# A change to a kernel

A Trainium2 kernel in raw Bass. Each change is traced through the code before it is run; then its result is given, and at the end why.

## The inputs

From the reference program:

~~~python
kernel_name = 'mk_recurrent_d2_jaxref_r8_cf61c7'
~~~

The reference program's inputs, by name, type and shape:

~~~text
L0_attn_x: float32 [1, 1024, 512]
L0_attn_Wqk_w: float32 [128, 512]
L0_attn_Wqk_b: float32 [128]
L0_attn_Wv_w: float32 [64, 512]
L0_attn_Wv_b: float32 [64]
L0_attn_Wo_w: float32 [512, 64]
L0_attn_Wo_b: float32 [512]
L0_ffn_W_base: float32 [512, 512]
L0_ffn_b_base: float32 [512]
L0_ffn_W_router: float32 [8, 512]
L0_ffn_A: float32 [8, 16, 512]
L0_ffn_B: float32 [8, 512, 16]
L1_attn_Wq: float32 [4096, 512]
L1_attn_Wk: float32 [1024, 512]
L1_attn_Wv: float32 [1024, 512]
L1_attn_Wo: float32 [512, 4096]
L1_attn_q_norm_w: float32 [128]
L1_attn_k_norm_w: float32 [128]
L1_ffn_w_up_codes: int32 [704512]
L1_ffn_w_up_absmax: float32 [11008]
L1_ffn_b_up: float32 [1376]
L1_ffn_w_up_lora_a: float32 [512, 16]
L1_ffn_w_up_lora_b: float32 [16, 1376]
L1_ffn_w_down_codes: int32 [704512]
L1_ffn_w_down_absmax: float32 [11008]
L1_ffn_b_down: float32 [512]
L1_ffn_w_down_lora_a: float32 [1376, 16]
L1_ffn_w_down_lora_b: float32 [16, 512]
~~~

## The kernel

This version passes the check below. Parts that the changes do not touch are left out, as marked.

~~~python
import math
import numpy as np
import concourse.bass as bass
from concourse import mybir
from contextlib import ExitStack
F32 = mybir.dt.float32
F32R = mybir.dt.float32r
I32 = mybir.dt.int32
ALU = mybir.AluOpType
ACT = mybir.ActivationFunctionType
AX = mybir.AxisListType
P = 128
TOK, D = 1024, 512
NT, KT = TOK // P, D // P
H0, E0 = 8, 8
NEXP, RANK0 = 8, 16
HKV, GRP, HD = 8, 4, 128
# ... lines 18 to 21 left out
WBASE_H, WBASE_L = 4096, 6144
NVAR = 256
WVAR_H, WVAR_L = 8192, 9216
# ... lines 25 to 31 stand in the diff
KTR = 12288
VN = 14336
PT = 16384
# ... lines 35 to 55 left out
R_BV, R_BO, R_BB = 0, 64, 64 + D
NROWS = 64 + 2 * D
# ... lines 58 to 65 left out
def _cut(src, hi, lo, n, step):
    return [(src + a, hi + a, lo + a, min(step, n - a)) for a in range(0, n, step)]
L0_CHUNKS = (_cut(0, WQK_H, WQK_L, 2048, RAWC) + _cut(2048, WVAR_H, WVAR_L, KT * NVAR, 512)
             + _cut(3072, WBASE_H, WBASE_L, 2048, RAWC) + _cut(5120, WEXP_H, WEXP_L, 512, 512)
# ... lines 70 to 72 left out
QL1 = NL0
QFF = QL1 + 8 * HKV
FF_CHUNKS = ([(True, 0, LA_H, LA_L, 512, P)]
             + [(False, u * 1024 + a, FW[u] + a, FW[u] + 1024 + a, 512, P) for u in (0, 1) for a in (0, 512)]
             + [(True, 512 + a, LB_H + a, LB_L + a, 704, RANK1) for a in (0, 704)]
             + [(True, 1920 + a, DLA_H + a, DLA_L + a, 704, P) for a in (0, 704)]
             + [(True, 3328, DLB_H, DLB_L, 512, RANK1)])
# ... lines 80 to 85 stand in the diff
    nk = i + 1
    group = {a: [kb for kb in range(nk) if 3 - (nk - 1 - kb) * 4 // nk == a] for a in range(4)}
    s1, s2 = n + 1 < STEPS, n + 2 < STEPS
    seq = []
    def put(*names, when=True):
# ... lines 91 to 118 stand in the diff
T_LN0, T_QK, T_VAR, T_HW, T_ATT = 0, 8, 16, 24, 32
T_LN1 = T_ATT + 2 * H0 * NT
T_PRO = T_LN1 + NT
T_BASE = T_PRO + 6
S_ATT, S_PRO = NT, NT + 2 * H0 * 4
# ... lines 124 to 126 left out
PV_BASE = 2 * H0 * NT
OT_BASE = 2
EX_PRO = 2 * H0 * 4
EX_BASE = EX_PRO + 4
P_PER, V_PER = 56, 3
def _tables():
    t, s, w, pv = T_BASE, S_BASE, W_BASE, PV_BASE
    at = {}
# ... lines 135 to 149 left out
        for kb in range(n % NT + 1):
# ... lines 151 to 155 left out
def w1_place(c):
    return (c * 768, 768) if c < 4 else (WOUT + (c - 4) * 512, 512)
def at(g, i, name):
    if isinstance(g, int):
        return AT[8 * g + i, name]
    return g * (AT[8 + i, name] - AT[i, name]) + AT[i, name]
def hold(eng, sem, value, passed):
    eng.wait_ge(sem, value)
    if not isinstance(value, int):
        eng.sem_inc(passed, 1)
class Tally:
    def __init__(self, eng, sem, passed):
        self.eng, self.sem, self.passed, self.base, self.n = eng, sem, passed, 0, 0
# ... lines 169 to 171 left out
    def settle(self):
        hold(self.eng, self.sem, self.base + self.n, self.passed)
    def link(self, ins):
        self.done(ins)
        self.settle()
# ... lines 177 to 190 left out
        t.base, t.n = 0, s + (HKV - 1) * t.per
    for i in range(1, NT):
        slot(HKV - 1, i)
def program(nc, x, w0, w1, codes, absmax, lora, consts, rows, rel, out):
    with ExitStack() as ctx:
        def sb(name, shape, dt=F32):
            return ctx.enter_context(nc.sbuf_tensor(name, shape, dt))
        def sem(name):
            return ctx.enter_context(nc.semaphore(name))
# ... lines 200 to 203 left out
        G = sb("G", [P, NT * D])
# ... lines 205 to 207 left out
        QN = sb("QN", [P, 5 * HD])
# ... lines 209 to 227 left out
        LA = DQ[:, :, :].rearrange("p a n -> p (a n)")
        HN = LA[:, 0:1024]
        VN0 = LA[:, 1024:1536]
        ROWS = LA[:, 1536:1536 + NROWS]
        PBF = PB[:, :, :, :].rearrange("p a b n -> p (a b n)")
        XS = [PBF[:, t * D:(t + 1) * D] for t in range(4)]
        XN = [PBF[:, (4 + t) * D:(5 + t) * D] for t in range(4)]
        TMP = [PBF[:, (8 + t) * D:(9 + t) * D] for t in range(6)]
# ... lines 236 to 238 left out
        S = [ctx.enter_context(nc.psum_tensor(f"S{k}", [P, 1024], F32)) for k in range(2)]
        T = [ctx.enter_context(nc.psum_tensor(f"T{k}", [P, 512], F32)) for k in range(2)]
        VB = ctx.enter_context(nc.psum_tensor("VB", [P, 512], F32))
        WB = ctx.enter_context(nc.psum_tensor("WB", [P, 512], F32))
        in_const = sem("in_const")
        in_rows = sem("in_rows")
        in_x = [sem(f"in_x{k}") for k in range(4)]
# ... lines 246 to 253 left out
        t_full = sem("t_full")
        t_act = sem("t_act")
        t_free = sem("t_free")
        s_full = sem("s_full")
        s_free = sem("s_free")
        w_full = sem("w_full")
        w_free = sem("w_free")
# ... lines 261 to 266 left out
        w_high = sem("w_high")
        split = sem("split")
        vpad_ready = sem("vpad_ready")
        v_split = sem("v_split")
        squares = sem("squares")
        inv_ready = sem("inv_ready")
        qk_ready = sem("qk_ready")
# ... lines 274 to 279 stand in the diff
        hw_ready = sem("hw_ready")
        y_ready = sem("y_ready")
        y_tanh = sem("y_tanh")
# ... lines 283 to 295 left out
        a_chain = sem("a_chain")
        v_chain = sem("v_chain")
        p_chain = sem("p_chain")
# ... lines 299 to 304 stand in the diff
            return R[0:p, off:off + n].bitcast(F32)
        @block.sync
        def _(sp):
            sp.dma_start(C[:, :], consts).then_inc(in_const, 16)
            for t in range(4):
                sp.dma_start(XS[t], x[t * P:(t + 1) * P, :]).then_inc(in_x[t], 16)
            def raw(q, src, rows_=P):
                if q >= 2:
                    sp.wait_ge(split, q - 1)
                n = src.shape[-1]
                sp.dma_start(RAW[0:rows_, q % 2, 0:n], src).then_inc(in_raw[q % 2], 16)
            for q in range(2):
                src, _, _, n = L0_CHUNKS[q]
                raw(q, w0[:, src:src + n])
            sp.dma_start(ROWS, rows).then_inc(in_rows, 16)
            for t in range(4, NT):
                sp.wait_ge(xn_ready, t - 3)
                sp.dma_start(XS[t % 4], x[t * P:(t + 1) * P, :]).then_inc(in_x[t % 4], 16)
                if t >= 5:
                    src, _, _, n = L0_CHUNKS[t - 3]
                    raw(t - 3, w0[:, src:src + n])
            for q in range(5, NL0):
                src, _, _, n = L0_CHUNKS[q]
                raw(q, w0[:, src:src + n])
# ... lines 329 to 335 stand in the diff
                    sp.wait_ge(split, g * 8 + q - 1)
                    sp.dma_start(RAW[:, q % 2, 0:n], w1[bass.ds(g * P, P), a:a + n]).then_inc(in_raw[q % 2], 16)
            sp.wait_ge(t_full, T_ATT + (2 * H0 - 1) * NT)
            for t in range(4):
                sp.dma_start(XS[t], x[t * P:(t + 1) * P, :]).then_inc(in_x[t], 16)
            w1_chunk(0, 0)
            w1_chunk(0, 1)
            for t in range(NT):
                sp.wait_ge(x1_ready, t + 1)
                sp.dma_start(x1_dram[t * P:(t + 1) * P, :], XS[t % 4]).then_inc(out_x1[t % 4], 16)
                if t + 4 < NT:
# ... lines 347 to 354 stand in the diff
            def load_codes(g, i):
                if isinstance(g, int):
                    cc = (8 * g + i) // 4
                    if cc:
                        sp.wait_ge(dq_selected, cc)
                    else:
                        sp.wait_ge(xn_ready, 2 * NT)
                        sp.wait_ge(t_free, T_LN1 + NT)
                    sp.dma_start(CODES, codes[cc * P:(cc + 1) * P, :]).then_inc(in_codes, 16)
                else:
                    sp.wait_ge(dq_selected, g * 2 + i // 4)
                    sp.dma_start(CODES, codes[bass.ds(g * (2 * P) + i // 4 * P, P), :]).then_inc(in_codes, 16)
            def slot(g, i):
# ... lines 368 to 375 stand in the diff
                        w1_chunk(g + 1, 2)
                        w1_chunk(g + 1, 3)
# ... lines 378 to 386 stand in the diff
                    for q in {5: (0, 1), 6: (2, 3, 4), 7: (5, 6)}[i]:
                        ff_chunk(q)
                if jj == 0 and not (isinstance(g, int) and 8 * g + i == 0):
# ... lines 390 to 401 left out
            sp.wait_ge(t_full, AT[STEPS - 1, "last"] + 1)
# ... lines 403 to 423 left out
        def _(pool):
# ... lines 425 to 427 left out
            def low_half(q, hi, lo, n, np_=P):
                hold(pool, w_high, q + 1, p_passed)
                e.tensor_tensor(r(lo, n, np_), RAW[0:np_, q % 2, 0:n], rf(hi, n, np_), ALU.subtract).then_inc(split, 1)
            def rstd(t):
                k = t % 2
                hold(pool, var_ready, t + 1, p_passed)
                ch.link(e.tensor_scalar(VE[:, k:k + 1], MV[:, k, 1:2], 1.0, LN_EPS, ALU.mult, ALU.add))
                e.tensor_tensor(RSTD[:, k:k + 1], VE[:, k:k + 1], C[:, C_EXP:C_EXP + 1], ALU.pow).then_inc(rstd_ready, 1)
            def divide(m, a, L, count, scale):
                k = m % 2 * 4 + a
                hold(pool, exp_done, count, p_passed)
                ch.link(e.tensor_tensor(RI[:, k:k + 1], SM[:, k:k + 1], C[:, C_EXP + 5:C_EXP + 6], ALU.pow))
                e.tensor_scalar(PB[:, m % 2, a, 0:L], PB[:, m % 2, a, 0:L], RI[:, k:k + 1], scale,
                                ALU.mult, ALU.mult).then_inc(probs_ready, 1)
            def inverse_rms(g, m, count):
                k = m % 2
                hold(pool, squares, count, p_passed)
                ch.link(e.tensor_scalar(SQB[:, k, :], SQ[:, k, :], 1.0 / HD, RMS_EPS, ALU.mult, ALU.add))
                ch.link(e.tensor_tensor(SQC[:, k, :], SQB[:, k, :], C[:, C_EXP:C_EXP + 5], ALU.pow))
                e.tensor_tensor(INV[:, k, :], SQC[:, k, :], C[:, bass.ds(g * 5 + C_ISL, 5)], ALU.mult)\
                    .then_inc(inv_ready, 1)
# ... lines 449 to 478 stand in the diff
                divide(0, a, P, EX_PRO + a + 1, 1.0)
            def slot(g, i):
# ... lines 481 to 483 left out
                for it in slot_items(known if isinstance(g, int) else i):
                    if it == "V":
                        b = i % NT
                        if i < 2:
                            hold(pool, t_act, T_PRO + 3 * i + 1, p_passed)
                        if i >= 2:
                            hold(pool, t_act, at(g, i - 2, "PKV") + 1, p_passed)
                        elif i == 1:
                            hold(pool, t_act, g * 60 + (AT[NT - 1, "PKV"] - 60 + 1), p_passed)
# ... lines 493 to 510 left out
            for u in range(2, 2 * FT):
                hold(pool, fw_high, u - 1, p_passed)
                k = FW[u % 3]
                src = PBF[:, u % 2 * 1024:(u % 2 + 1) * 1024]
                e.tensor_tensor(r(k + 1024, 1024), src, rf(k, 1024), ALU.subtract).then_inc(fw_split, 1)
        @block.scalar
        def _(act):
            e = nc.scalar
            act.wait_ge(in_const, 16)
            def high_xt(k, t):
                act.wait_ge(t_full, k + 1)
                e.activation(XT[:, 0, :, t * P:(t + 1) * P], T[k % 2][:, :].rearrange("p (k n) -> p k n", k=KT),
                             ACT.Copy).then_inc(t_act, 1)
            def high_half(q, hi, n, np_=P, count=None):
                act.wait_ge(in_raw[q % 2], 16 * (q // 2 + 1) if count is None else count)
                e.activation(r(hi, n, np_), RAW[0:np_, q % 2, 0:n], ACT.Copy).then_inc(w_high, 1)
# ... lines 527 to 531 left out
            for u in range(8):
                blk = u // 2
                k = T_QK + u
                act.wait_ge(t_full, k + 1)
                if u >= 2:
                    act.wait_ge(t_free, k - 1)
                e.activation(TMP[u % 2], T[k % 2][:, :], ACT.Identity, bias=C[:, C_BQK + blk:C_BQK + blk + 1])\
                    .then_inc(t_act, 1)
            for t in range(NT):
                k = T_VAR + t
                act.wait_ge(t_full, k + 1)
# ... lines 543 to 545 left out
            for t in range(NT):
                k = T_HW + t
                act.wait_ge(t_full, k + 1)
# ... lines 549 to 551 left out
                if t >= 1:
                    act.wait_ge(y_ready, t)
# ... lines 554 to 557 left out
            act.wait_ge(y_ready, NT)
            act.wait_ge(gate_done, NT - 2)
            e.activation(TMP[2 + (NT - 1) % 2], G[:, (NT - 1) * D:NT * D], ACT.Tanh, scale=0.5).then_inc(y_tanh, 1)
            def high_pt(k, c):
                act.wait_ge(t_full, k + 1)
# ... lines 563 to 566 left out
                return T[k % 2]
            def exp0(n, a):
                u = n * 4 + a
# ... lines 570 to 576 stand in the diff
                             accum_out=SM[:, k:k + 1]).then_inc(exp_done, 1)
            for a in range(4):
                exp0(0, a)
            for n in range(2 * H0):
                for kb in range(NT):
                    c = n * NT + kb
                    k = T_ATT + c
                    act.wait_ge(t_full, k + 1)
# ... lines 585 to 599 stand in the diff
                    e.activation(JUNK[:, m % 2 * 5 + a, :], WB[:, a * HD:(a + 1) * HD], ACT.Square,
                                 accum_out=SQ[:, m % 2, a:a + 1]).then_inc(squares, 1)
                return k
            def squares_k(m, tcount, tk):
                act.wait_ge(t_full, tcount)
                e.activation(JUNK[:, m % 2 * 5 + 4, :], tk[:, 0:HD], ACT.Square, accum_out=SQ[:, m % 2, 4:5]).then_inc(squares, 1)
                e.activation(VS[:, m % 4, :], tk[:, HD:2 * HD], ACT.Copy).then_inc(t_act, 1)
            def high_qk(m, tq, tk, bq, bk):
                act.wait_ge(t_full, tq)
                e.activation(r(QT + m % 2 * 1024, 512), bq[:, :], ACT.Copy, scale=QKW[:, 0:1]).then_inc(t_act, 1)
                act.wait_ge(t_full, tk)
                e.activation(r(KTR + m % NT * P, P), bk[:, 0:P], ACT.Copy, scale=QKW[:, 1:2]).then_inc(t_act, 1)
            def exp1(m, a, L, count):
                act.wait_ge(s_free, count)
# ... lines 614 to 638 left out
            def slot(g, i):
# ... lines 640 to 642 left out
                for it in slot_items(known):
                    if it[0] == "T":
                        kb = it[1]
                        c = at(g, i, ("PV", kb))
                        act.wait_ge(t_full, at(g, i, it) + 1)
# ... lines 648 to 650 left out
                    elif it[0] == "EX":
                        exp1(i + 1, it[1], L, at(g, i, ("S", it[1])) + (1 - S_PRO))
                    elif it == "PQ":
                        sum_squares(i + 2, at(g, i, "PQ") + 1, None)
                    elif it == "PKV":
                        squares_k(i + 2, at(g, i, "PKV") + 1, T[AT[known, "PKV"] % 2])
                    elif it == "QK":
                        high_qk(i + 2, at(g, i, "QT") + 1, at(g, i, "KT") + 1,
                                T[AT[known, "QT"] % 2], T[AT[known, "KT"] % 2])
                    elif it == "E":
                        act.wait_ge(pv_done, at(g, i, ("PV", i % NT)) + 1)
                        e.activation(r(OT + i % 2 * 1024, 512), VB[:, :], ACT.Copy).then_inc(ot_high, 1)
                    elif it[0] == "CH":
                        c = it[1]
# ... lines 665 to 673 stand in the diff
                    elif it == "DA":
                        lines(g, i, 0)
                    elif it == "DB":
                        lines(g, i, 1)
            slots(act, [], slot)
            def high_xla(tg):
                k = T_END + tg * (FT + 1)
                act.wait_ge(t_full, k + 1)
# ... lines 682 to 688 left out
            act.wait_ge(w_full, W_END)
# ... lines 690 to 692 left out
            for tg in range(2):
                k = T_END + tg * (FT + 1)
                for j in range(FT):
                    u = tg * FT + j
                    kk = k + 1 + j
                    act.wait_ge(t_full, kk + 1)
                    if u >= 2:
                        act.wait_ge(t_free, T_END + (u - 2) // FT * (FT + 1) + (u - 2) % FT + 2)
# ... lines 701 to 708 left out
                for tt in range(4):
                    act.wait_ge(y_ready, NT + tg * 4 + tt + 1)
                    e.activation(DQ[:, tt, 0:D], PBF[:, Y_AT[tt] * D:(Y_AT[tt] + 1) * D], ACT.Tanh, scale=0.5)\
                        .then_inc(y_tanh, 1)
        @block.vector
        def _(dve):
# ... lines 715 to 724 stand in the diff
                    .then_inc(xn_ready, 1)
            def low_xt(k, t):
                dve.wait_ge(t_act, k + 1)
                e.tensor_tensor(XT[:, 1, :, t * P:(t + 1) * P], T[k % 2][:, :].rearrange("p (k n) -> p k n", k=KT),
                                XT[:, 0, :, t * P:(t + 1) * P].bitcast(F32), ALU.subtract).then_inc(t_free, 1)
            dve.wait_ge(in_const, 16)
            ch.done(e.tensor_scalar(QKW[:, 0:1], C[:, C_QKW:C_QKW + 1], 1.0 / math.sqrt(HD), None, ALU.mult))
# ... lines 732 to 745 stand in the diff
                dve.wait_ge(t_act, k + 1)
                dve.wait_ge(t_free, k)
                m = C_MASK + 2 * (blk // 2)
                hi = r(PT + u % 2 * 512, 512)
                ch.done(e.tensor_copy(hi, TMP[u % 2]))
                ch.link(e.tensor_scalar(TMP[4], TMP[u % 2], C[:, m + 1:m + 2], None, ALU.mult))
                dst = (QS if blk < 2 else KS) + blk % 2 * 1024 + nt * 512
                e.scalar_tensor_tensor(r(dst, 512), hi.bitcast(F32), C[:, m:m + 1], TMP[4],
                                       ALU.mult, ALU.add).then_inc(t_free, 1)
            dve.wait_ge(in_rows, 16)
            for t in range(NT):
                k = T_VAR + t
                dve.wait_ge(t_act, k + 1)
                ch.done(e.tensor_copy(RT[:, 0, t * 8:t * 8 + 8], T[k % 2][:, 192:200]))
                e.tensor_tensor(VN0[:, t * 64:t * 64 + 64], T[k % 2][:, 0:64], ROWS[:, R_BV:R_BV + 64], ALU.add)\
                    .then_inc(t_free, 1)
# ... lines 762 to 767 left out
            e.tensor_tensor(by_e(1), by_e(0), over_e(RT[:, 3, 0:NT]), ALU.subtract).then_inc(row_ready, 1)
# ... lines 769 to 777 left out
            ch.link(e.tensor_tensor(cmp4(1), pj, pe_, ALU.is_equal))
            tri = C[:, C_TRI:C_TRI + 64].unsqueeze(1).to_broadcast([P, NT, 64])
            c1 = CMP[:, 1, :].rearrange("p (t n) -> p t n", t=NT)
            ch.link(e.tensor_tensor(c1, c1, tri, ALU.mult))
            ch.link(e.tensor_tensor(CMP[:, 0, :], CMP[:, 0, :], CMP[:, 1, :], ALU.add))
            ch.link(e.tensor_reduce(RT[:, 5, :], CMP[:, 0, :].rearrange("p (n j) -> p n j", j=NEXP), AX.X, ALU.add))
            ch.link(e.scalar_tensor_tensor(RT[:, 6, :], RT[:, 5, :], 1.5, RT[:, 4, :], ALU.is_lt, ALU.mult))
            ch.link(e.tensor_reduce(RT[:, 3, 24:32], by_e(6), AX.X, ALU.add))
            ch.link(e.reciprocal(RT[:, 3, 32:40], RT[:, 3, 24:32]))
            ch.link(e.tensor_tensor(by_e(7), by_e(6), over_e(RT[:, 3, 32:40]), ALU.mult))
            ch.link(e.tensor_scalar(RT[:, 7, :], RT[:, 7, :], 2.0, None, ALU.mult))
            hn = HN.rearrange("p (n r) -> p n r", r=RANK0)
            e.tensor_tensor(hn, hn, RT[:, 7, :].unsqueeze(2).to_broadcast([P, 64, RANK0]), ALU.mult)\
# ... lines 791 to 797 stand in the diff
                e.scalar_tensor_tensor(G[:, t * D:(t + 1) * D], TMP[2 + t % 2], 1.0, G[:, t * D:(t + 1) * D],
                                       ALU.add, ALU.mult).then_inc(gate_done, 1)
            for t in range(NT):
                k = T_HW + t
                dve.wait_ge(t_act, k + 1)
                o = OT + t % 2 * 256
                e.tensor_tensor(r(o + P, P), T[k % 2][:, 0:P], rf(o, P), ALU.subtract).then_inc(t_free, 1)
# ... lines 805 to 811 left out
            def max0(n, a):
                u = n * 4 + a
                dve.wait_ge(s_full, S_ATT + u + 1)
                k = n % 2 * 4 + a
                if n >= 2:
                    dve.wait_ge(exp_done, u - 7)
                e.tensor_reduce(NM[:, k:k + 1], S[u % 2][:, :], AX.X, ALU.max, negate=True).then_inc(max_ready, 1)
            def low_pt(k, c, bank, kc):
                dve.wait_ge(t_act, k)
                o = PT + kc % 3 * 1024
                e.tensor_tensor(r(o + 512, 512), bank[:, :], rf(o, 512), ALU.subtract).then_inc(t_free, 1)
            for a in range(4):
                max0(0, a)
# ... lines 825 to 854 stand in the diff
            def copy_k(tcount, tk, tprev):
                dve.wait_ge(t_act, tcount)
                dve.wait_ge(t_full, tprev)
                e.tensor_copy(QN[:, 4 * HD:5 * HD], tk[:, 0:HD]).then_inc(t_free, 1)
            def scale_qk(m, icount, tcopy):
                dve.wait_ge(inv_ready, icount)
                dve.wait_ge(t_free, tcopy)
                k = m % 2
                e.tensor_tensor(QN[:, 0:4 * HD].rearrange("p (a n) -> p a n", a=4),
                                WB[:, :].rearrange("p (a n) -> p a n", a=4),
                                INV[:, k, 0:4].unsqueeze(2).to_broadcast([P, 4, HD]), ALU.mult).then_inc(w_free, 1)
                e.tensor_scalar(QN[:, 4 * HD:5 * HD], QN[:, 4 * HD:5 * HD], INV[:, k, 4:5], None, ALU.mult)\
                    .then_inc(qk_ready, 1)
            def low_qk(m, tq, tk, bq, bk):
                o = QT + m % 2 * 1024
                dve.wait_ge(t_act, tq)
                e.scalar_tensor_tensor(r(o + 512, 512), bq[:, :], QKW[:, 0:1], rf(o, 512), ALU.mult, ALU.subtract)\
                    .then_inc(t_free, 1)
                o = KTR + m % NT * P
                dve.wait_ge(t_act, tk)
                e.scalar_tensor_tensor(r(o + TOK, P), bk[:, 0:P], QKW[:, 1:2], rf(o, P), ALU.mult, ALU.subtract)\
                    .then_inc(t_free, 1)
# ... lines 877 to 889 left out
            def combine(g, i, part):
                jj = i % 4
                chunk = g * 2 + i // 4
                if jj == 0 and part == 0 and not (isinstance(g, int) and 8 * g + i == 0):
                    dve.wait_ge(in_absmax, chunk * 16)
                    e.tensor_tensor(DQ[:, 1, :], DQ[:, 1, :], DQ[:, 3, :], ALU.mult).then_inc(dq_scaled, 1)
# ... lines 896 to 907 left out
            def slot(g, i):
# ... lines 909 to 911 left out
                for it in slot_items(known):
                    if it[0] == "S":
# ... lines 914 to 916 left out
                        if a == 0 and i > 0:
                            prev = (at(g, i - 1, "last") + 1) if i >= 1 else None
                            dve.wait_ge(t_full, prev)
# ... lines 920 to 922 left out
                    elif it == "WO":
                        dve.wait_ge(w_full, at(g, i, "WO") + 1)
                        t = (i - 1) % NT
                        dve.wait_ge(w_free, at(g, i, "WO"))
                        e.tensor_tensor(G[:, t * D:(t + 1) * D], G[:, t * D:(t + 1) * D], WB[:, :], ALU.add)\
                            .then_inc(w_free, 1)
                    elif it == "PKV":
                        prev = T_BASE if known == 0 and isinstance(g, int) else at(g, i - 1, "KT") + 1
                        copy_k(at(g, i, "PKV") + 1, T[AT[known, "PKV"] % 2], prev)
                    elif it == "QN":
                        scale_qk(i + 2, n0 + 3, at(g, i, "PKV") + 1)
                    elif it == "QK":
                        low_qk(i + 2, at(g, i, "QT") + 1, at(g, i, "KT") + 1,
                               T[AT[known, "QT"] % 2], T[AT[known, "KT"] % 2])
                    elif it == "E":
                        o = OT + i % 2 * 1024
                        dve.wait_ge(ot_high, n0 + 3)
                        e.tensor_tensor(r(o + 512, 512), VB[:, :], rf(o, 512), ALU.subtract).then_inc(ot_low, 1)
                    elif it[0] in ("CH", "FC"):
# ... lines 942 to 948 stand in the diff
                            dve.wait_ge(w_high, q + 1)
                        e.tensor_tensor(r(lo, n, np_), RAW[0:np_, q % 2, 0:n], rf(hi, n, np_), ALU.subtract)\
# ... lines 951 to 957 left out
            e.tensor_tensor(DQ[:, 1, :], DQ[:, 1, :], DQ[:, 3, :], ALU.mult).then_inc(dq_scaled, 1)
            dve.wait_ge(w_full, W_END)
            dve.wait_ge(w_free, W_END - 1)
            e.tensor_tensor(G[:, 7 * D:8 * D], G[:, 7 * D:8 * D], WB[:, :], ALU.add).then_inc(w_free, 1)
            def low_xla(tg):
                k = T_END + tg * (FT + 1)
                dve.wait_ge(t_act, k + 1)
                e.tensor_tensor(r(XLA + 512, 512, RANK1), T[k % 2][0:RANK1, :], rf(XLA, 512, RANK1), ALU.subtract)\
                    .then_inc(t_free, 1)
            def y_of(u):
# ... lines 968 to 970 left out
                e.tensor_tensor(y, S[tt // 2][:, tt % 2 * D:(tt % 2 + 1) * D], C[:, C_BD:C_BD + D], ALU.add)\
                    .then_inc(y_ready, 1)
            def result(u):
                tt = u % 4
                dve.wait_ge(y_ready, NT + u + 1)
# ... lines 976 to 981 left out
                e.tensor_tensor(xx, xx, y, ALU.add).then_inc(out_done, 1)
                dve.wait_ge(out_done, u + 1)
            low_xla(0)
            for tg in range(2):
                k = T_END + tg * (FT + 1)
                for j in range(FT):
# ... lines 988 to 990 left out
                    src = PBF[:, 2048 + u % 2 * 512:2560 + u % 2 * 512]
# ... lines 992 to 995 left out
                    e.tensor_tensor(r(o + 512, 512), src, rf(o, 512), ALU.subtract).then_inc(t_free, 1)
# ... lines 997 to 1011 left out
        def _(pe):
            e = nc.tensor
            def mm3(dst, lh, ll, rh, rl, start, stop):
                e.matmul(dst, lh, rh, start=start, stop=False)
                e.matmul(dst, lh, rl, start=False, stop=False)
                return e.matmul(dst, ll, rh, start=False, stop=stop)
            def xt(half, kt, a, n):
                return XT[:, half, kt, a:a + n]
            def ring(k):
                if isinstance(k, int) and k < 2:
                    return
                pe.wait_ge(t_free, k - 1)
            def transpose_x(k, t, count):
                ring(k)
                pe.wait_ge(xn_ready, count)
                for kt in range(KT):
                    last = e.transpose(T[k % 2][:, kt * P:(kt + 1) * P], XN[t % 4][:, kt * P:(kt + 1) * P], IDENT)
                last.then_inc(t_full, 1)
# ... lines 1030 to 1033 left out
            pe.wait_ge(t_free, NT)
            for u in range(8):
# ... lines 1036 to 1038 left out
                for kt in range(KT):
                    c = kt * 512 + blk * P
                    last = mm3(T[k % 2][:, :], r(WQK_H + c, P), r(WQK_L + c, P), xt(0, kt, nt * 512, 512),
                               xt(1, kt, nt * 512, 512), kt == 0, kt == KT - 1)
                last.then_inc(t_full, 1)
            pe.wait_ge(split, W0_VAR)
            for t in range(NT):
                k = T_VAR + t
                ring(k)
                for kt in range(KT):
                    c = kt * NVAR
                    last = mm3(T[k % 2][:, 0:NVAR], xt(0, kt, t * P, P), xt(1, kt, t * P, P), r(WVAR_H + c, NVAR),
                               r(WVAR_L + c, NVAR), kt == 0, kt == KT - 1)
# ... lines 1052 to 1076 stand in the diff
                u = n * 4 + a
# ... lines 1078 to 1084 stand in the diff
                    kc = KS + h // 4 * 1024 + c * 512
                    last = e.matmul(S[u % 2][:, c * 512:(c + 1) * 512], R[b:b + 32, qc:qc + P],
                                    R[b:b + 32, kc:kc + 512], start=True, stop=True)
# ... lines 1088 to 1101 stand in the diff
                e.matmul(VB[:, :], v, r(o + 512, 512), start=False, stop=end).then_inc(pv_done, 1)
            for n in range(2 * H0):
# ... lines 1104 to 1111 stand in the diff
                    for a in range(4):
                        last = e.transpose(T[k % 2][:, a * P:(a + 1) * P], PB[:, n % 2, a, kb * P:(kb + 1) * P], IDENT)
                    last.then_inc(t_full, 1)
                    if c >= 2:
                        values0(c - 2)
            values0(2 * H0 * NT - 2)
            values0(2 * H0 * NT - 1)
            for t in range(NT):
                qg = t // 4
                pe.wait_ge(ot_low, qg + 1)
                pe.wait_ge(split, W0_O)
                if t:
# ... lines 1124 to 1132 stand in the diff
                    pe.wait_ge(split, chunks + kt + 1)
                    c = kt * 768
                    last = mm3(WB[:, :], xt(0, kt, m % NT * P, P), xt(1, kt, m % NT * P, P), r(W_H + c, 512),
                               r(W_L + c, 512), kt == 0, kt == KT - 1)
                last.then_inc(w_full, 1)
            def project_kv(m, k, bank):
                ring(k)
                for kt in range(KT):
                    c = kt * 768 + 512
                    last = mm3(bank[:, 0:256], xt(0, kt, m % NT * P, P), xt(1, kt, m % NT * P, P), r(W_H + c, 256),
                               r(W_L + c, 256), kt == 0, kt == KT - 1)
                last.then_inc(t_full, 1)
            def transpose_qk(count, kq, kk, bq, bk):
                pe.wait_ge(qk_ready, count)
# ... lines 1147 to 1149 left out
                last.then_inc(t_full, 1)
                ring(kk)
                e.transpose(bk[:, 0:P], QN[:, 4 * HD:5 * HD], IDENT).then_inc(t_full, 1)
            def scores1(m, a, L, wait_s, wait_t, bank):
                if a == 0:
                    pe.wait_ge(t_free, wait_t)
# ... lines 1156 to 1162 left out
            pe.wait_ge(t_free, T_LN1 + NT)
# ... lines 1164 to 1172 left out
            def values1(g, i, kb):
                known = 8 * g + i if isinstance(g, int) else i
                pe.wait_ge(t_free, at(g, i, ("T", kb)) + 1)
# ... lines 1176 to 1180 left out
                mm3(VB[:, :], r(VN + kb * P, P), r(VN + TOK + kb * P, P), r(o, 512), r(o + 512, 512),
                    kb == 0, kb == i % NT).then_inc(pv_done, 1)
            def output1(g, count_ot, wait_w, m, first):
                pe.wait_ge(ot_low, count_ot)
                pe.wait_ge(w_free, wait_w)
                for a in range(GRP):
                    if first:
                        pe.wait_ge(split, g * 8 + (QL1 + 5 + a))
# ... lines 1189 to 1191 left out
                last.then_inc(w_full, 1)
            def slot(g, i):
# ... lines 1194 to 1196 left out
                for it in slot_items(known):
# ... lines 1198 to 1201 left out
                    elif it[0] == "T":
                        kb = it[1]
# ... lines 1204 to 1211 left out
                        last.then_inc(t_full, 1)
# ... lines 1213 to 1228 left out
            def product_xla(tg):
# ... lines 1230 to 1234 left out
                last.then_inc(t_full, 1)
            pe.wait_ge(split, QFF + FF_LA)
            product_xla(0)
            for tg in range(2):
                k = T_END + tg * (FT + 1)
                def up(j):
# ... lines 1241 to 1250 left out
                    if j == 0:
                        pe.wait_ge(t_free, k + 1)
                        pe.wait_ge(split, QFF + FF_LB)
                    mm3(T[kk % 2][:, :], r(LB_H + j * P, P, RANK1), r(LB_L + j * P, P, RANK1), r(XLA, 512, RANK1),
                        r(XLA + 512, 512, RANK1), False, True).then_inc(t_full, 1)
                def down(j):
                    u, kk = tg * FT + j, k + 1 + j
                    pe.wait_ge(t_free, kk + 1)
                    if tg and j == 0:
                        pe.wait_ge(y_ready, NT + 4)
                        pe.wait_ge(z_low, 1)
                    if not tg and j == 0:
                        pe.wait_ge(ot_low, STEPS + 2)
# ... lines 1264 to 1354 left out
~~~

## The check

Each version is built for the chip and then run in the instruction-level simulator with its race detector on. The run must end, and the outputs must be finite and agree with the reference within bounds. A version can fail by a data race, a semaphore race, a deadlock, NaN or inf, wrong values, a read of memory that it has not written, or a refusal by the build. The simulator fills memory that was never written with NaN and refuses most reads of bytes that still belong to an earlier tile. The race detector takes semaphore waits and drains, with what follows from them, as order. Queue order serves between TensorE's matmuls and transposes, except in the row-tile case below; on another engine it does not order a compute instruction's write after an earlier compute instruction's read, whatever the distance. It also counts as data races, when nothing orders them, two engines on one PSUM bank and 32-partition quadrant, reads included; two matmuls from different row tiles of one tiling mode into one bank and quadrant; and two Pool instructions in which different Q7 cores both read or both write the same 16 partitions, the cores being counted from each operand's start partition. A wait on an engine's compute instruction covers its earlier compute instructions. Most reads of SBUF or PSUM bytes last written under another tensor's name are refused, padding included.

## Change 1, to the kernel above

~~~diff
--- before.py
+++ after.py
@@ -25,7 +25,7 @@
 WEXP_H, WEXP_L = 10240, 10752
 WO0_H, WO0_L = 11264, 11776
 QS, KS = 12288, 14336
-VPAD = 0
+VPAD_AT = (0, 1024, 2048, 3072, 8192, 9216, 4096, 5120)
 W_H, W_L = 0, 5120
 WOUT = KT * 768
 QT = 10240
@@ -80,6 +80,8 @@
 FF_LA, FF_W, FF_LB, FF_DLA, FF_DLB = 1, (3, 5), 7, 9, 10
 FF_EARLY = 7
 NFFC = len(FF_CHUNKS)
+SCORE_AT = {0: 0, 1: 1, 3: 2, 5: 3}
+EXP_AT = {1: 0, 2: 1, 4: 2, 6: 3}
 STEPS = NT * HKV
 def slot_items(n):
     i = n % NT
@@ -91,28 +93,25 @@
         if when:
             seq.extend(names)
     put("V")
+    put(("CH", 4), when=n > 0 and i == 1)
     for a in range(4):
         put(("S", a), when=s1)
-        if a == 1:
+        if a == 0:
             put("PQ", "PKV", when=s2)
-        if a == 2:
-            put("QN", when=s2)
         if a > 0:
             put(("NR", a - 1), when=s1)
+        if a == 3:
+            put("QN", when=s2)
+            put("WO", when=n > 0)
         put(*[("T", kb) for kb in group[a]])
-        if a == 0:
-            put("WO", when=n > 0)
         put(("EX", a), when=s1)
-        if n < STEPS - NT and (i == 5 and a > 0 or i == 6 and a == 0):
-            put(("CH", a - 1 if i == 5 else 3))
-        if n and i == 0 and a > 0:
-            put(("CH", a + 3))
+        put(("CH", a + 5), when=n > 0 and i == 1 and a < 3)
+        put(("CH", a), when=n < STEPS - NT and i == 5)
         if n >= STEPS - 2:
             put(("FC", a + 4 * (i - 6)), when=a + 4 * (i - 6) < FF_EARLY)
         if a == 1:
             put("DA")
     put("QK", when=s2)
-    put(("CH", 7), when=n and i == 0)
     put(("NR", 3), when=s1)
     put("E", "DB")
     return seq
@@ -274,6 +273,7 @@
         var_ready = sem("var_ready")
         rstd_ready = sem("rstd_ready")
         xn_ready = sem("xn_ready")
+        tmp_ready = sem("tmp_ready")
         x1_ready = sem("x1_ready")
         row_ready = sem("row_ready")
         row_exp = sem("row_exp")
@@ -299,6 +299,8 @@
         v_passed = sem("v_passed")
         p_passed = sem("p_passed")
         block = ctx.enter_context(nc.Block())
+        def y_bank(t):
+            return S[t // 2 % 2][:, t % 2 * 512:(t % 2 + 1) * 512]
         def r(off, n, p=P):
             return R[0:p, off:off + n]
         def rf(off, n, p=P):
@@ -329,7 +331,7 @@
             sp.dma_start(REL[:, :], rel).then_inc(out_dq, 16)
             def w1_chunk(g, c):
                 q = QL1 + c
-                a, n = (c * 768, 768) if c < 4 else (WOUT + (c - 4) * 512, 512)
+                a, n = w1_place(c)
                 if isinstance(g, int):
                     raw(q + 8 * g, w1[g * P:(g + 1) * P, a:a + n])
                 else:
@@ -347,8 +349,8 @@
                     sp.wait_ge(xn_ready, NT + t + 1)
                     sp.wait_ge(out_x1[t % 4], 16)
                     sp.dma_start(XS[t % 4], x[(t + 4) * P:(t + 5) * P, :]).then_inc(in_x[t % 4], 16)
-                if t >= 2:
-                    w1_chunk(0, t)
+            for c in range(2, 6):
+                w1_chunk(0, c)
             def ff_chunk(q):
                 lowrank, src, _, _, n, np_ = FF_CHUNKS[q]
                 raw(QFF + q, (lora if lowrank else wd_dram)[0:np_, src:src + n], np_)
@@ -368,8 +370,11 @@
                 jj = i % 4
                 if jj == 0:
                     load_codes(g, i)
+                if i == 1:
+                    w1_chunk(g, 6)
+                    w1_chunk(g, 7)
                 if not (isinstance(g, int) and g == HKV - 1):
-                    if i == 1:
+                    if i == 2:
                         w1_chunk(g + 1, 0)
                         w1_chunk(g + 1, 1)
                     if i == 5:
@@ -378,9 +383,6 @@
                     if i == 6:
                         w1_chunk(g + 1, 4)
                         w1_chunk(g + 1, 5)
-                    if i == 8:
-                        w1_chunk(g + 1, 6)
-                        w1_chunk(g + 1, 7)
                 elif i >= 5:
                     if i == 5:
                         sp.wait_ge(out_dq, 16 * (2 * 1024 // DQN + 2))
@@ -449,30 +451,49 @@
             hold(pool, in_const, 16, p_passed)
             rstd(0)
             rstd(1)
+            rstd(2)
             for q in range(NL0):
                 src, hi, lo, n = L0_CHUNKS[q]
                 low_half(q, hi, lo, n)
-                if 2 + q < NT:
-                    rstd(2 + q)
+                if 3 + q < NT:
+                    rstd(3 + q)
+            src = VN0.rearrange("p (b h e) -> p b h e", b=NT, h=H0)
+            def pad_values(b, nb):
+                whole = r(VPAD_AT[b], nb * 1024).rearrange("p (b n) -> p b n", b=nb)
+                for h in range(H0):
+                    o = h * P + 2 * E0 * h
+                    hi_ap, lo_ap = whole[:, :, o:o + E0], whole[:, :, o + E0:o + 2 * E0]
+                    ch.link(e.tensor_copy(hi_ap, src[:, b:b + nb, h, :]))
+                    e.tensor_tensor(lo_ap, src[:, b:b + nb, h, :], hi_ap.bitcast(F32), ALU.subtract)\
+                        .then_inc(vpad_ready, 1)
+            hold(pool, t_full, T_QK + 8, p_passed)
+            ch.link(e.memset(rf(VPAD_AT[0], 4096), 0.0))
+            hold(pool, t_full, T_VAR + NT, p_passed)
+            ch.link(e.memset(rf(VPAD_AT[4], 2048), 0.0))
+            hold(pool, t_free, T_VAR + NT, p_passed)
+            pad_values(0, 4)
+            pad_values(4, 2)
             hold(pool, s_full, NT, p_passed)
-            ch.link(e.memset(rf(VPAD, 8192), 0.0))
-            hold(pool, t_free, T_VAR + NT, p_passed)
-            src = VN0.rearrange("p (b h e) -> p b h e", b=NT, h=H0)
-            whole = r(VPAD, 8192).rearrange("p (b n) -> p b n", b=NT)
-            for h in range(H0):
-                o = h * P + 2 * E0 * h
-                hi_ap, lo_ap = whole[:, :, o:o + E0], whole[:, :, o + E0:o + 2 * E0]
-                ch.link(e.tensor_copy(hi_ap, src[:, :, h, :]))
-                e.tensor_tensor(lo_ap, src[:, :, h, :], hi_ap.bitcast(F32), ALU.subtract).then_inc(vpad_ready, 1)
+            ch.link(e.memset(rf(VPAD_AT[6], 2048), 0.0))
             for n in range(2 * H0):
                 for a in range(4):
                     divide(n, a, TOK, n * 4 + a + 1, 1.0 / math.sqrt(H0 * E0))
-            for t in range(NT + 2):
+                if n == 0:
+                    pad_values(6, 2)
+            def w1_low(c):
+                off, n = w1_place(c)
+                low_half(QL1 + c, W_H + off, W_L + off, n)
+            for t in range(NT + 1):
                 if t < NT:
-                    rstd(NT + t)
-                if t >= 2:
-                    off, n = w1_place(t - 2)
-                    low_half(QL1 + t - 2, W_H + off, W_L + off, n)
+                    hold(pool, tmp_ready, t + 1, p_passed)
+                    hold(pool, in_x[t % 4], 16 * (t // 4 + 3), p_passed)
+                    e.tensor_tensor(XS[t % 4], XS[t % 4], TMP[t % 4], ALU.add).then_inc(x1_ready, 1)
+                if t:
+                    rstd(NT + t - 1)
+                if t >= NT - 1:
+                    w1_low(t - (NT - 1))
+            w1_low(2)
+            w1_low(3)
             for m in range(2):
                 inverse_rms(0, m, 5 * m + 5)
             for a in range(4):
@@ -570,7 +591,7 @@
                 act.wait_ge(max_ready, u + 1)
                 if n >= 2 and a == 0:
                     act.wait_ge(t_full, T_ATT + (n - 1) * NT)
-                if u == 0:
+                if u == 4:
                     act.wait_ge(gate_done, NT)
                 k = n % 2 * 4 + a
                 e.activation(PB[:, n % 2, a, :], S[u % 2][:, :], ACT.Exp, bias=NM[:, k:k + 1],
@@ -585,15 +606,18 @@
                     if c >= 3:
                         act.wait_ge(pv_done, c - 2)
                     e.activation(r(PT + c % 3 * 1024, 512), T[k % 2][:, :], ACT.Copy).then_inc(t_act, 1)
-                    if kb % 2 == 1 and n + 1 < 2 * H0:
-                        exp0(n + 1, kb // 2)
+                    if kb in EXP_AT and n + 1 < 2 * H0:
+                        exp0(n + 1, EXP_AT[kb])
                 if n % H0 == H0 - 1:
                     qg = n // H0
                     act.wait_ge(pv_done, (n + 1) * NT)
                     e.activation(r(OT + qg * 1024, 512), VB[:, :], ACT.Copy).then_inc(ot_high, 1)
             for t in range(NT):
                 high_xt(T_LN1 + t, t)
-                high_half(QL1 + t, W_H + w1_place(t)[0], w1_place(t)[1])
+                if t in (4, 5):
+                    high_half(QL1 + t - 4, W_H + w1_place(t - 4)[0], w1_place(t - 4)[1])
+            for c in (2, 3):
+                high_half(QL1 + c, W_H + w1_place(c)[0], w1_place(c)[1])
             def sum_squares(m, wcount, k):
                 act.wait_ge(w_full, wcount)
                 for a in range(4):
@@ -665,9 +689,10 @@
                         if c == 0:
                             act.wait_ge(t_full, at(g, i, "PKV") + 1)
                         if c == 4:
-                            act.wait_ge(w_full, at(g, i, "WO") + 1)
+                            act.wait_ge(w_full, at(g, i, "PQ"))
                         q = QL1 + c
-                        high_half(q, W_H + w1_place(c)[0], w1_place(c)[1], count=(g + 1) * 64 + 16 * (q // 2 + 1))
+                        high_half(q, W_H + w1_place(c)[0], w1_place(c)[1],
+                                  count=(g + (c < 4)) * 64 + 16 * (q // 2 + 1))
                     elif it[0] == "FC":
                         _, _, hi, _, n, np_ = FF_CHUNKS[it[1]]
                         high_half(QFF + it[1], hi, n, np_)
@@ -715,10 +740,12 @@
             e = nc.vector
             ch = Tally(dve, v_chain, v_passed)
             ch.per = V_PER
-            def normalise(t, src, slot_):
+            def stats(t, src):
                 k = t % 2
                 ch.link(e.bn_stats(ST[:, k, :], src))
                 e.bn_aggr(MV[:, k, :], ST[:, k, :]).then_inc(var_ready, 1)
+            def apply(t, src, slot_):
+                k = t % 2
                 dve.wait_ge(var_ready, t + 1)
                 dve.wait_ge(rstd_ready, t + 1)
                 e.tensor_scalar(XN[slot_], src, MV[:, k, 0:1], RSTD[:, k:k + 1], ALU.subtract, ALU.mult)\
@@ -732,14 +759,18 @@
             e.memset(CMP[:, 0, 0:8], 0.0).then_inc(dq_scaled, 1)
             ch.done(e.tensor_copy(QKW[:, 1:2], C[:, C_QKW + 1:C_QKW + 2]))
             ch.done(e.tensor_scalar(SLC[:, :], C[:, C_SLOPE:C_SLOPE + 4], -1.0, None, ALU.mult))
-            for t in range(NT):
-                dve.wait_ge(in_x[t % 4], 16 * (t // 4 + 1))
-                if t >= 4:
-                    dve.wait_ge(t_full, t - 3)
-                normalise(t, XS[t % 4], t % 4)
-                if t:
-                    low_xt(t - 1, t - 1)
-            low_xt(NT - 1, NT - 1)
+            for t in range(NT + 2):
+                if t < NT:
+                    dve.wait_ge(in_x[t % 4], 16 * (t // 4 + 1))
+                    if t >= 2:
+                        dve.wait_ge(xn_ready, t - 1)
+                    stats(t, XS[t % 4])
+                if 1 <= t <= NT:
+                    if t >= 5:
+                        dve.wait_ge(t_full, t - 4)
+                    apply(t - 1, XS[(t - 1) % 4], (t - 1) % 4)
+                if t >= 2:
+                    low_xt(t - 2, t - 2)
             for u in range(8):
                 blk, nt = u // 2, u % 2
                 k = T_QK + u
@@ -791,7 +822,7 @@
                 .then_inc(hw_ready, 1)
             def ffn0_out(t):
                 dve.wait_ge(s_full, t + 1)
-                e.tensor_tensor(G[:, t * D:(t + 1) * D], S[t % 2][:, 0:D], ROWS[:, R_BB:R_BB + D], ALU.add)\
+                e.tensor_tensor(G[:, t * D:(t + 1) * D], y_bank(t), ROWS[:, R_BB:R_BB + D], ALU.add)\
                     .then_inc(y_ready, 1)
             def gate(t):
                 dve.wait_ge(y_tanh, t + 1)
@@ -825,30 +856,38 @@
             for n in range(2 * H0):
                 for kb in range(NT):
                     c = n * NT + kb
-                    if kb % 2 == 0 and n + 1 < 2 * H0:
-                        max0(n + 1, kb // 2)
+                    if kb in SCORE_AT and n + 1 < 2 * H0:
+                        max0(n + 1, SCORE_AT[kb])
                     low_pt(T_ATT + c + 1, c, T[(T_ATT + c) % 2], c)
                 if n % H0 == H0 - 1:
                     o = OT + n // H0 * 1024
                     dve.wait_ge(ot_high, n // H0 + 1)
                     e.tensor_tensor(r(o + 512, 512), VB[:, :], rf(o, 512), ALU.subtract).then_inc(ot_low, 1)
-            for t in range(NT):
-                dve.wait_ge(w_full, t + 1)
-                dve.wait_ge(in_x[t % 4], 16 * (t // 4 + 3))
-                if t == 0:
-                    dve.wait_ge(t_full, T_LN1)
-                tmp = TMP[t % 2]
-                e.tensor_tensor(tmp, WB[:, :], ROWS[:, R_BO:R_BO + D], ALU.add).then_inc(w_free, 1)
-                dve.wait_ge(w_free, t + 1)
-                ch.link(e.scalar_tensor_tensor(tmp, tmp, 0.5, G[:, t * D:(t + 1) * D], ALU.mult, ALU.mult))
-                e.tensor_tensor(XS[t % 4], XS[t % 4], tmp, ALU.add).then_inc(x1_ready, 1)
-                dve.wait_ge(x1_ready, t + 1)
-                if t >= 4:
-                    dve.wait_ge(t_full, T_LN1 + t - 3)
-                normalise(NT + t, XS[t % 4], t % 4)
-                if t:
-                    low_xt(T_LN1 + t - 1, t - 1)
-            low_xt(T_LN1 + NT - 1, NT - 1)
+            for s in range(NT + 3):
+                if s < NT:
+                    dve.wait_ge(w_full, s + 1)
+                    if s == 0:
+                        dve.wait_ge(t_full, T_LN1)
+                    if s >= 4:
+                        dve.wait_ge(x1_ready, s - 3)
+                    tmp = TMP[s % 4]
+                    e.tensor_tensor(tmp, WB[:, :], ROWS[:, R_BO:R_BO + D], ALU.add).then_inc(w_free, 1)
+                    dve.wait_ge(w_free, s + 1)
+                    e.scalar_tensor_tensor(tmp, tmp, 0.5, G[:, s * D:(s + 1) * D], ALU.mult, ALU.mult)\
+                        .then_inc(tmp_ready, 1)
+                if 1 <= s <= NT:
+                    t = s - 1
+                    dve.wait_ge(x1_ready, t + 1)
+                    if t >= 2:
+                        dve.wait_ge(xn_ready, NT + t - 1)
+                    stats(NT + t, XS[t % 4])
+                if 2 <= s <= NT + 1:
+                    t = s - 2
+                    if t >= 4:
+                        dve.wait_ge(t_full, T_LN1 + t - 3)
+                    apply(NT + t, XS[t % 4], t % 4)
+                if s >= 3:
+                    low_xt(T_LN1 + s - 3, s - 3)
             ch.link(e.memset(G[:, :], 0.0))
             for k in range(4):
                 dve.wait_ge(out_x1[k], 32)
@@ -942,7 +981,7 @@
                         if it[0] == "CH":
                             hi, n = w1_place(it[1])
                             q, np_, hi, lo = QL1 + it[1], P, W_H + hi, W_L + hi
-                            dve.wait_ge(w_high, (g + 1) * 8 + q + 1)
+                            dve.wait_ge(w_high, (g + (it[1] < 4)) * 8 + q + 1)
                         else:
                             _, _, hi, lo, n, np_ = FF_CHUNKS[it[1]]
                             q = QFF + it[1]
@@ -1052,25 +1091,29 @@
                 last.then_inc(t_full, 1)
             pe.wait_ge(split, W0_BASE)
             def base(t):
-                if t >= 2:
-                    pe.wait_ge(y_ready, t - 1)
+                if t >= 4:
+                    pe.wait_ge(y_ready, t - 3)
                 for kt in range(KT):
                     c = kt * 512
-                    mm3(S[t % 2][:, 0:D], xt(0, kt, t * P, P), xt(1, kt, t * P, P), r(WBASE_H + c, D),
+                    mm3(y_bank(t), xt(0, kt, t * P, P), xt(1, kt, t * P, P), r(WBASE_H + c, D),
                         r(WBASE_L + c, D), kt == 0, False)
-            base(0)
-            base(1)
+            for t in range(3):
+                base(t)
             pe.wait_ge(hw_ready, 1)
             pe.wait_ge(split, W0_EXP)
-            for t in range(NT):
+            def transpose_hn(t):
                 k = T_HW + t
                 ring(k)
                 e.transpose(T[k % 2][:, 0:P], HN[:, t * P:(t + 1) * P], IDENT).then_inc(t_full, 1)
-                if t >= 2:
-                    base(t)
-                pe.wait_ge(t_free, k + 1)
+            transpose_hn(0)
+            for t in range(NT):
+                if t + 1 < NT:
+                    transpose_hn(t + 1)
+                if t + 3 < NT:
+                    base(t + 3)
+                pe.wait_ge(t_free, T_HW + t + 1)
                 o = OT + t % 2 * 256
-                mm3(S[t % 2][:, 0:D], r(o, P), r(o + P, P), r(WEXP_H, D), r(WEXP_L, D), False, True)\
+                mm3(y_bank(t), r(o, P), r(o + P, P), r(WEXP_H, D), r(WEXP_L, D), False, True)\
                     .then_inc(s_full, 1)
             def scores0(n, a):
                 qg, h = n // H0, n % H0
@@ -1078,7 +1121,7 @@
                 if u >= 2:
                     pe.wait_ge(exp_done, u - 1)
                 else:
-                    pe.wait_ge(y_ready, NT - 1 + u)
+                    pe.wait_ge(y_ready, NT - 2 + 2 * u)
                 b = h % 4 * 32
                 qc = QS + h // 4 * 1024 + (qg * 4 + a) * P
                 for c in range(2):
@@ -1088,14 +1131,15 @@
                 last.then_inc(s_full, 1)
             for a in range(4):
                 scores0(0, a)
-            pe.wait_ge(vpad_ready, H0)
             def values0(c):
                 n, kb = c // NT, c % NT
                 h = n % H0
                 pe.wait_ge(t_free, T_ATT + c + 1)
                 if n == H0 and kb == 0:
                     pe.wait_ge(ot_low, 1)
-                v = r(VPAD + kb * 1024 + h * P, P)
+                v = r(VPAD_AT[kb] + h * P, P)
+                if n == 0 and kb in (0, 4, 6):
+                    pe.wait_ge(vpad_ready, {0: 1, 4: 2, 6: 3}[kb] * H0)
                 o = PT + c % 3 * 1024
                 first, end = h == 0 and kb == 0, h == H0 - 1 and kb == NT - 1
                 e.matmul(VB[:, :], v, r(o, 512), start=first, stop=False)
@@ -1104,8 +1148,8 @@
                 for kb in range(NT):
                     c = n * NT + kb
                     k = T_ATT + c
-                    if kb % 2 == 0 and n + 1 < 2 * H0:
-                        scores0(n + 1, kb // 2)
+                    if kb in SCORE_AT and n + 1 < 2 * H0:
+                        scores0(n + 1, SCORE_AT[kb])
                     if kb == 0:
                         pe.wait_ge(probs_ready, 4 * (n + 1))
                     ring(k)
@@ -1124,9 +1168,10 @@
                     pe.wait_ge(w_free, t)
                 o = OT + qg * 1024 + t % 4 * P
                 mm3(WB[:, :], r(o, P), r(o + 512, P), r(WO0_H, D), r(WO0_L, D), True, True).then_inc(w_full, 1)
-                if t:
-                    transpose_x(T_LN1 + t - 1, t - 1, NT + t)
-            transpose_x(T_LN1 + NT - 1, NT - 1, 2 * NT)
+                if t >= 2:
+                    transpose_x(T_LN1 + t - 2, t - 2, NT + t - 1)
+            for t in (NT - 2, NT - 1):
+                transpose_x(T_LN1 + t, t, NT + t + 1)
             def project_q(m, wait_w, chunks):
                 pe.wait_ge(w_free, wait_w)
                 for kt in range(KT):
~~~

### Trace

1. The hunks in order.
   - `VPAD_AT`: eight scattered value blocks in R.
   - `SCORE_AT`/`EXP_AT`, `slot_items`: PQ/PKV move to a=0, QN and WO to a=3, CH 0..3 to i==5, CH 4..7 to i==1.
   - `tmp_ready`, `y_bank`: new semaphore; S split into four one-bank halves.
   - SP: w1 chunks 2..5 after the x1 loop; 6, 7 at i==1; next group's 0, 1 at i==2.
   - Pool: `rstd(2)` earlier, three VPAD memsets, residual add on XS, only chunks 0..3 lowered.
   - ACT: gate wait at u==4, `EXP_AT`, chunks 0..3, new CH counts.
   - DVE: `stats`/`apply` split, `y_bank`, `SCORE_AT`, a three-stage residual loop over TMP[0..3], CH wait.
   - PE: base lookahead, `transpose_hn`, y_ready and vpad waits, LN1 transposes one trip later.

2. VPAD. Does a memset hit weights still read? Blocks 0..3 are 0..4095 and follow `t_full, T_QK + 8`, after the QK products. Blocks 4, 5 are 8192..10239, the WVAR span, after `T_VAR + NT`. Blocks 6, 7 are 4096..6143, WBASE_H, after `s_full, NT`. PE products follow `split`, so the writes and reads of the halves come first too. Block pairs are contiguous as `pad_values` views them. Each memset is linked. Eight increments per call give 8, 16, 24, matching `{0: 1, 4: 2, 6: 3}[kb] * H0`. Closed.

3. Can PE block pool before `pad_values(6, 2)`? `values0(6)` comes at c=8, after `probs_ready` 8. Pool does divide(0), pad(6), divide(1); divide(1) needs exp_done 8, from ACT kb=6 of n=0, for which PE needs only earlier blocks. No cycle.

4. Score schedule. n=0: scores u=4,5,6,7 at kb 0,1,3,5 wait exp_done 3,4,5,6. exp u=4 runs at ACT kb=1, u=5 at kb=2, u=6 at kb=4, u=7 at kb=6. Score u=6 at kb=3 needs exp u=4, whose max is at DVE kb=0. u=8 at n=1, kb=0 needs exp_done 7, met at kb=4. Bank S[u%2] is reused only after exp u-2. The last n issues none.

5. `y_bank`. t=0..3 take the four banks; base(4) waits y_ready 1, base(7) y_ready 4, each the reader of t-4. scores0 u=0 writes all of S[0], last used by t=4, 5: y_ready 6. u=1 needs 8; `NT - 2 + 2 * u` gives 6 and 8. Open groups lie in different banks, so the Trainium skill's PSUM rule on `first_mm` clearing a bank's bits does not bite. base(4) at loop t=1 needs ffn0_out(0). The DVE lines placing it are left out; ACT's printed `y_ready, t` wait at t=1 already needs it there. PE has issued transpose_hn(2) by then, so low(1) and low(2) are both reachable.

6. Does exp0(0,·) overwrite TMP before the gates end? PB[0] covers PBF 0..4095; TMP starts at 8*512 = 4096, which is PB[1]. The first write there is u=4, where the wait now stands. XS and XN in PB[0] are long consumed, through t_full.

7. First LN. Trip t=2: wait xn_ready 1, stats(2), apply(1), low_xt(0). MV and RSTD slot 0 are rewritten after apply(0). apply(4) at t=5 waits t_full 1, covering XN[0]. Pool rstd(2) needs stats(2), which needs rstd(0) only; rstd(3+q) follows low_half(q), needing ACT's high half q and nothing of later rows. Trips 8 and 9 drain apply(7), low_xt(6), low_xt(7). VE is also safe, since var_ready follows xn_ready, which follows the earlier pow.

8. Residual loop. s=0: t_full T_LN1 covers all PB reads, so TMP[0..3] are free. s=4 waits x1_ready 1, pool's read of TMP[0]. Pool add waits in_x 48 for t<4 and 64 for t>=4: two first-layer loads plus reloads agree. SP reloads XS after xn_ready and out_x1. The add is SBUF only, legal on Pool.

9. Deadlock there? DVE s=2 needs w_full 3, x1_ready 2, rstd(NT). Pool t=1 does add(1) then rstd(NT), needing stats(NT) at s=1. PE t=2 issues its product before transpose 0, which waits xn_ready NT+1 from s=2. low_xt 0 at s=3 follows. At s=7 PE has product 7, then transpose 5 on apply(5) of the same trip. The tail transposes 6, 7 follow s=8, 9. Parity of MV across t=0, 1 is ordered by earlier t_act waits, which follow xn_ready. The G memset follows x1_ready 8, hence the last G read.

10. Chunks 0..3. ACT highs 0, 1 after high_xt(4), (5); pool lows 0 and 1 at t=7, 8 after rstd(NT+6), (NT+7). Both highs need only transposes 4, 5. High 2 needs SP's raw after split QL1+1. W_H and W_L overwrite VPAD bytes only after t_full beyond T_LN1, so after `values0`.

11. Split is now raised by pool (0..3) and then DVE (4..). Could DVE's chunk 4 count ahead of pool's chunk 3? SP loads chunk 4 after split QL1+3 only, so the DMA gives no order. But DVE reaches slot 1 only after the prologue's normalised q, needing inv_ready; pool's `inverse_rms(0, ...)` stands behind `w1_low(3)`, and project_q itself waits for all four chunks. Ordered.

12. Slot 1: CH4 waits w_full at(PQ), the count before PQ, so slot 0's WO (the previous group's last token) is done. `(g + (c < 4))` gives g*64 and g*8 for 4..7 of the same group, right since CH moved into it. SP chunk 6 waits for chunk 4, chunk 7 for chunk 5, lowered at start and a=0. CH7 at a=2 precedes WO at a=3. Chunk (g+1, 0) at i==2 waits for chunk 6. No cycle.

13. Slot 5: CH0 at a=0 follows PKV, the last product (m=7) of this group; CH2, CH3 wait for SP loads gated on CH0, CH1. Slot 6 PQ takes the next group's chunks. Closed.

14. WB order is PQ, then WO. WO needs w_free from QN, earlier in DVE's list; QN needs pool's `inverse_rms`, which waits for ACT's squares. The counters come from `_tables` (partly left out) over the same list. In the loop, n=1 and n=9 give the same items, so strides hold.

15. Nothing found. The riskiest new access is Pool's in-place add on XS from TMP, closed by `tmp_ready, t + 1`, the `in_x` wait and DVE's `x1_ready, s - 3`. The left-out table and DVE lines keep some doubt. Forecast: the run ends clean with matching values.

Verdict before the run: it passes the check (chance of passing: 80 in 100).

### Result

The version passed the check.

## Why change 1 passed

A near version deadlocked:

~~~text
DeadlockException: Deadlock detected!
simulate(): machine quiescent with 30 timeline(s) still parked — deadlock:
  core 0 I-2375: parked on SemWait { wait: SyncWait { sync_type: semaphore, id: 125, ant_name: Some("t_full"), wait_mode: sem_ge_imm, wait_value: Some(161), wait_reg: None }, receive_overhead_ns: 8 }
  core 0 I-4271: parked on SemWait { wait: SyncWait { sync_type: semaphore, id: 130, ant_name: Some("w_full"), wait_mode: sem_ge_imm, wait_value: Some(3), wait_reg: None }, receive_overhead_ns: 7 }
[cut]
~~~

From that version to this one:

~~~diff
--- before.py
+++ after.py
@@ -350,6 +350,6 @@
                     sp.wait_ge(out_x1[t % 4], 16)
                     sp.dma_start(XS[t % 4], x[(t + 4) * P:(t + 5) * P, :]).then_inc(in_x[t % 4], 16)
-                if t in (2, 3, 4, 5):
-                    w1_chunk(0, t)
+            for c in range(2, 6):
+                w1_chunk(0, c)
             def ff_chunk(q):
                 lowrank, src, _, _, n, np_ = FF_CHUNKS[q]
@@ -481,4 +481,7 @@
                 if n == 0:
                     pad_values(6, 2)
+            def w1_low(c):
+                off, n = w1_place(c)
+                low_half(QL1 + c, W_H + off, W_L + off, n)
             for t in range(NT + 1):
                 if t < NT:
@@ -488,7 +491,8 @@
                 if t:
                     rstd(NT + t - 1)
-            for c in range(4):
-                off, n = w1_place(c)
-                low_half(QL1 + c, W_H + off, W_L + off, n)
+                if t >= NT - 1:
+                    w1_low(t - (NT - 1))
+            w1_low(2)
+            w1_low(3)
             for m in range(2):
                 inverse_rms(0, m, 5 * m + 5)
@@ -611,6 +615,8 @@
             for t in range(NT):
                 high_xt(T_LN1 + t, t)
-                if t < 4:
-                    high_half(QL1 + t, W_H + w1_place(t)[0], w1_place(t)[1])
+                if t in (4, 5):
+                    high_half(QL1 + t - 4, W_H + w1_place(t - 4)[0], w1_place(t - 4)[1])
+            for c in (2, 3):
+                high_half(QL1 + c, W_H + w1_place(c)[0], w1_place(c)[1])
             def sum_squares(m, wcount, k):
                 act.wait_ge(w_full, wcount)
@@ -1163,7 +1169,8 @@
                 o = OT + qg * 1024 + t % 4 * P
                 mm3(WB[:, :], r(o, P), r(o + 512, P), r(WO0_H, D), r(WO0_L, D), True, True).then_inc(w_full, 1)
-                if t:
-                    transpose_x(T_LN1 + t - 1, t - 1, NT + t)
-            transpose_x(T_LN1 + NT - 1, NT - 1, 2 * NT)
+                if t >= 2:
+                    transpose_x(T_LN1 + t - 2, t - 2, NT + t - 1)
+            for t in (NT - 2, NT - 1):
+                transpose_x(T_LN1 + t, t, NT + t + 1)
             def project_q(m, wait_w, chunks):
                 pe.wait_ge(w_free, wait_w)
~~~

The riskiest place is the second-layer normalisation pipeline. On the vector queue, trip s waits `w_full, s + 1` first and applies row s - 2 later in the same trip. `xn_ready` NT+1 for row 0 therefore needs `w_full` 3, and PE must issue product 2 before transposing row 0. The line that secures this is `if t >= 2: transpose_x(T_LN1 + t - 2, t - 2, NT + t - 1)`, placed after the product of trip t.

The near version had `transpose_x(T_LN1 + t - 1, t - 1, NT + t)` under `if t:`. At t=1 PE waits for `xn_ready` 9 with only two products issued. The vector engine parks on `w_full` 3, as the message prints. ACT's `high_xt` parks on `t_full` 161, which is T_LN1 + 1 = 160 + 1. The rule is plain in-order queue waiting, read from the code; the printed part of the message shows the `w_full` 3 and `t_full` 161 waits, while PE's own wait on `xn_ready` 9 is read from the code.

The other hunks remove further cycles, likely but not run separately. SP's chunk 2 waits `split` QL1+1, which needs pool's chunk 0. In the near version that came only after the whole pool loop, while SP still owed row 7's reload and ACT's `high_half` of chunk 2 stood before later `high_xt` calls. Now SP loads chunks 2 to 5 after its loop, and ACT handles chunks 2 and 3 after its own.

On a chip. No chip run of this version is shown, and a pass in the simulator leaves that open.

The trace in hindsight. The forecast was right. Step 9 decided it: product 2 precedes transpose 0, whose `xn_ready` NT+1 comes from s=2. The near version's message confirms that pairing.

Step 1 is false in one count: "three-stage residual loop". The loop has four stages: the product with its scaling, `stats`, `apply` and `low_xt`, at s, s-1, s-2 and s-3. Nothing rested on it.

Step 10 traced the chunk order correctly but did not name the cycle through SP's reloads that this order avoids.

Steps 5 and 14 rested partly on left-out lines, the placement of `ffn0_out` and part of `_tables`. Step 7's order of ACT's `high_half` calls and step 2's WQK offsets were not printed either. The pass settles these for the simulator.

To carry over. When a loop on one engine is software-pipelined one stage deeper, check that the feeding engine issues every product the consumer's trip waits for before it blocks on that trip's output, and that DMA and conversion waits in the same loops do not stand ahead of what they depend on.
